# A change to a kernel

A Trainium2 kernel in raw Bass. Each change is traced through the code before it is run; then its result is given, and at the end why.

## The inputs

From the reference program:

~~~python
kernel_name = 'mk_early_fusion_d1_tok_img768_r4_4321bd'
~~~

The reference program's inputs, by name, type and shape:

~~~text
x: float32 [4, 3, 64, 64]
txt: float32 [4, 128, 192]
L0_tok_conv_w: float32 [192, 3, 4, 4]
L0_tok_conv_b: float32 [192]
L0_tok_k_w: float32 [96, 192]
L0_tok_k_b: float32 [96]
L0_tok_v_w: float32 [96, 192]
L0_tok_v_b: float32 [96]
L0_tok_q_w: float32 [96, 192]
L0_tok_q_b: float32 [96]
L0_tok_proj_w: float32 [192, 96]
L0_tok_proj_b: float32 [192]
L0_attn_Wqkv: float32 [192, 576]
L0_attn_bqkv: float32 [576]
L0_attn_Wb1: float32 [192, 128]
L0_attn_Wb2: float32 [128, 60]
L0_attn_temperature: float32 [1]
L0_attn_Wproj: float32 [192, 192]
L0_attn_bproj: float32 [192]
L0_attn_ln_w: float32 [192]
L0_attn_ln_b: float32 [192]
L0_attn_mn_w: float32 [16]
L0_attn_mn_b: float32 [16]
L0_ffn_router_w: float32 [8, 192]
L0_ffn_w1: float32 [8, 512, 192]
L0_ffn_w2: float32 [8, 192, 512]
~~~

## The kernel

This version passes the check below. Parts that the changes do not touch are left out, as marked.

~~~python
from contextlib import ExitStack
from math import log, prod
import concourse.bass as bass
from concourse import mybir
ALU = mybir.AluOpType
ACT = mybir.ActivationFunctionType
F32 = mybir.dt.float32
F16 = mybir.dt.float16
BF16 = mybir.dt.bfloat16
I32 = mybir.dt.int32
U32 = mybir.dt.uint32
AX_X = mybir.AxisListType.X
P = 128
B = 4
NI = 256
D = 192
DC = D // 2
KD = 96
NP1 = 3 * 4 * 4 + 1
CT = 3
T = B * CT
IT = NI // P
H = 12
DH = D // H
SLOT = 4 * DH
HG = P // SLOT
G = H // HG
GB = G // 2
VS = 64.0
FS = 4.0
HIDDEN = -1e30
VE = DH + 1
R = 128
E = 8
FI = 512
MC = FI // P
NS = T * 2 + E - 1
NSP = NS + 1
LEAD = 7
STEP = 8
LAG = 2
assert (NS - LEAD) % STEP == 0
WIN = STEP + LAG
WINDOWS = [0] + list(range(LEAD - LAG, NS - LAG, STEP))
assert WIN * 3 < 32 and LEAD <= WIN
NTOK = T * P
WS = 256.0
RS = 64.0
# ... lines 49 to 52 left out
XW = W2L + MC * D
STG = 2048
EPS = 1e-5
PI = 3.141592653589793
RSQRT_MAGIC = float(0x5F3759DF)
NO_TOKEN = 100000.0
def build(nc, A, x2_dram, y_dram, out):
    with ExitStack() as ctx:
        def sb(name, shape, dt=F32):
            return ctx.enter_context(nc.sbuf_tensor(name, shape, dt))
        def sem(name):
            return ctx.enter_context(nc.semaphore(name))
        bank = [ctx.enter_context(nc.psum_tensor(f"bank{i}", [P, 512], F32)) for i in range(8)]
        def parts_of(name, *shapes):
# ... lines 67 to 69 left out
            for shape, n in zip(shapes, sizes):
                view = whole[0:shape[0], at_:at_ + n]
                names = "abc"[:len(shape) - 1]
                if len(names) > 1:
                    view = view.rearrange("p (" + " ".join(names) + ") -> p " + " ".join(names), **dict(zip(names, shape[1:])))
                views.append(view)
# ... lines 76 to 100 left out
        before = sb("before", [P, P])
# ... lines 102 to 177 left out
        def carve(words):
            at[0] += words
            return late[:, at[0] - words:at[0]]
# ... lines 181 to 187 left out
        pow8 = sb("pow8", [1, WIN])
        packf = sb("packf", [1, len(WINDOWS), WIN])
        packs = sb("packs", [1, len(WINDOWS), 2])
        packi = sb("packi", [1, len(WINDOWS), 2], I32)
        expert = sb("expert", [1, len(WINDOWS)], I32)
        imp = sb("imp", [P, E])
        gate = sb("gate", [P, 2, T])
# ... lines 195 to 295 left out
        s_w_high = sem("w_high")
        s_w_low = sem("w_low")
        s_iota_ready = sem("iota_ready")
        s_ls_ready = sem("ls_ready")
# ... lines 300 to 310 left out
        s_rows_ready = sem("rows_ready")
        s_expert_ready = sem("expert_ready")
        s_xg_clear = sem("xg_clear")
        s_gathered = [sem(f"gathered{i}") for i in range(4)]
        s_scattered = [sem(f"scattered{i}") for i in range(4)]
        s_xe_mm = sem("xe_mm")
        s_xe_ready = sem("xe_ready")
# ... lines 318 to 331 left out
        PT = T - CT
        rows_at = {8: 0}
        st_count = lambda t: t // CT * 2 + t % CT
        def turns(lag, n):
            order = [("tr", 0), ("tr", 1)]
            for t in range(T + 2):
                order += [("tr", t + 2)] * (t + 2 < T) + [("o", t - lag)] * (0 <= t - lag < n)
            return {k: n for n, k in enumerate(order)}
        use0, use1 = turns(4, PT), turns(5, PT - 2)
        parts = {"w1a": (FI, P, W1H, W1L), "w1b": (FI, P, W1BH, W1BL), "w2": (MC * D, P, W2H, W2L)}
        jobs = [(k, e0) for k in parts for e0 in range(0, E, STG // parts[k][0])]
        FIRST = 4
        staging = [late[:, n * STG:(n + 1) * STG] if n < FIRST else early[:, n % 2 * STG:(n % 2 + 1) * STG] for n in range(len(jobs))]
        high_at = {0: 4, 3: 5, 5: 6, 8: 7}
        low_at = {2: 4, 5: 5, 7: 6}
        def staged(n, half=None):
            kind, e0 = jobs[n]
            width, _rows, high, low = parts[kind]
            ne = STG // width
            es = slice(0, ne) if half is None else slice(half * ne // 2, (half + 1) * ne // 2)
            wx_ = by_expert[:, e0 + es.start:e0 + es.stop, :]
            return (staging[n][:, 0:ne * width].rearrange("p (e c) -> p e c", c=width)[:, es, :],
                    wx_[:, :, high:high + width], wx_[:, :, low:low + width])
        def twice(t, n):
            return eb[:, t % 2, n * D:(n + 1) * D].rearrange("p (h e) -> p h e", e=DH).unsqueeze(2).broadcast_to([P, H, 2, DH])
        def half_of(t, n, low):
            heads = qk[:, t, n * H:(n + 1) * H]
            if n == 0:
                return heads[:, :, 2 * low:2 * low + 2, :]
            return heads.rearrange("p h (a b) e -> p h a b e", b=2)[:, :, :, low, :]
# ... lines 362 to 365 left out
        def _(sp):
            for dst, src in ((cwb, A["cwb"]), (wtok, A["wtok"]), (btok, A["btok"]), (unit, A["unit"]), (pjt, A["pjt"]), (pjb, A["pjb"])):
                sp.dma_start(dst[:], src).then_inc(s_tok_loaded, 16)
            sp.dma_start(xp1, A["xp1"]).then_inc(s_img_loaded, 16)
            def weights(n):
                kind, e0 = jobs[n]
                width = parts[kind][0]
                cols = STG // width * width
                w = A[kind][:, e0 * width:e0 * width + cols]
                if kind == "w1b":
                    for r in range(2):
                        sp.dma_start(staging[n][r * 64:(r + 1) * 64, 0:cols], w).then_inc(s_w_loaded[n], 16)
                else:
                    sp.dma_start(staging[n][:, 0:cols], w).then_inc(s_w_loaded[n], 16)
            weights(0)
            for b in range(B):
                sp.dma_start(h[:, CT * b + IT, :], A["txt"][b]).then_inc(s_txt_loaded, 16)
# ... lines 383 to 386 left out
            for n in range(1, FIRST):
                weights(n)
            sp.wait_ge(s_wqhigh_ready, 2)
            sp.wait_ge(s_biaslow_ready, 1)
            for v in range(2):
                sp.dma_start(w_half[D - P + v:D - P + v + 1, 1, 1, 0:3 * D], bias_half[:, v, :]).then_inc(s_bias_placed, 16)
            sp.wait_ge(s_himg_mm, B)
            for n in range(FIRST, len(jobs)):
                if n >= FIRST + 2:
                    sp.wait_ge(s_w_low, n - 1)
                weights(n)
            for b in range(B):
                sp.wait_ge(s_xhi_ready, 2 * (b + 1))
# ... lines 400 to 402 left out
            for k in range(4):
                sp.wait_ge(s_scattered[k], 16 * len(range(k, NS, 4)))
            for b in range(B):
                for k in range(2):
                    r0 = k * NTOK + b * CT * P
                    sp.dma_start(yt[k][:, b * CT:(b + 1) * CT, :], y_dram[r0:r0 + CT * P, :].rearrange("(c p) d -> p c d", p=P)).then_inc(s_y_loaded[k][b], 16)
            for b in range(B):
# ... lines 410 to 413 left out
        def _(pool):
            step = [0]
            def link(ins):
                step[0] += 1
                ins.then_inc(s_pool_step, 1)
                pool.wait_ge(s_pool_step, step[0])
# ... lines 420 to 425 left out
            pool.memset(ln_fs[:], log(FS)).then_inc(s_pool_step, 1)
            step[0] = 7
            pool.wait_ge(s_pool_step, 7)
            for m in (ident, ident16, ident_b):
                pool.affine_select(out=m[:], in_=m[:], compare_op=ALU.not_equal, fill=1.0, base=0,
                                   pattern=[[-1, P]], channel_multiplier=1).then_inc(s_const_ready, 1)
            pool.affine_select(out=hidden[:], in_=hidden[:], compare_op=ALU.is_ge, fill=0.0, base=-1,
                               pattern=[[-1, P]], channel_multiplier=1).then_inc(s_const_ready, 1)
            pool.affine_select(out=before[:], in_=before[:], compare_op=ALU.is_ge, fill=0.0, base=-1,
                               pattern=[[1, P]], channel_multiplier=-1).then_inc(s_const_ready, 1)
            link(pool.affine_select(out=headmask[:], in_=headmask[:], compare_op=ALU.is_ge, fill=0.0, base=0,
                                    pattern=[[0, G], [-SLOT, HG], [0, VE]], channel_multiplier=1))
            pool.affine_select(out=headmask[:], in_=headmask[:], compare_op=ALU.is_ge, fill=0.0, base=SLOT - 1,
                               pattern=[[0, G], [SLOT, HG], [0, VE]], channel_multiplier=-1).then_inc(s_const_ready, 1)
            for dst, pattern, base, mul in ((iota_e, [[1, E]], -E, 0), (iota_p, [[1, P]], 0, 0), (iota_p16, [[1, P]], 0, 0),
                                            (row1, [[0, 1]], 1, 1), (choice1, [[1, 2 * T]], 1, 0)):
                pool.iota(dst[:], pattern, base=base, channel_multiplier=mul, allow_small_or_imprecise_dtypes=True).then_inc(s_iota_ready, 1)
            pool.wait_ge(s_wqhigh_ready, 2)
            pool.tensor_tensor(bias_half[:, 1, :], bq, bias_half[:, 0, :], ALU.subtract).then_inc(s_biaslow_ready, 1)
            pool.tensor_tensor(w_half[:, 1, 0, :], wq[:, 0, :], w_half[:, 0, 0, :], ALU.subtract).then_inc(s_wqlow_ready, 1)
            pool.tensor_tensor(w_half[0:D - P, 1, 1, :], wq[0:D - P, 1, :], w_half[0:D - P, 0, 1, :], ALU.subtract).then_inc(s_wqlow_ready, 1)
            def x_low(t):
                pool.wait_ge(s_xhigh_ready, 2 * (t + 1))
                pool.tensor_tensor(xs[:, t % 2, P:2 * P], xn[:, t % 2, 0:P], xs[:, t % 2, 0:P], ALU.subtract).then_inc(s_xlow_ready, 1)
                pool.tensor_tensor(xs[:, t % 2, P + D:2 * D], xn[:, t % 2, P:D], xs[:, t % 2, 2 * P:P + D], ALU.subtract).then_inc(s_xlow_ready, 1)
            x_low(0)
            x_low(1)
            for t in range(T):
                if t + 2 < T:
                    x_low(t + 2)
                pool.wait_ge(s_fhigh_ready, 2 * t + 2)
                if t == 0:
                    pool.wait_ge(s_w_low, FIRST)
                pool.tensor_tensor(half_of(t, 1, 1), twice(t, 1), half_of(t, 1, 0), ALU.subtract).then_inc(s_klow_ready, 1)
            def gated_values(b):
                w = slice(b * CT * H, (b + 1) * CT * H)
                g_ = gate1[:].rearrange("p t h -> p (t h)")[:, w]
                pool.tensor_tensor(v32[:, w, :], v32[:, w, :], g_.unsqueeze(2).broadcast_to([P, CT * H, DH]), ALU.mult).then_inc(s_gated, 1)
            def values_low(b):
                w = slice(b * CT * H, (b + 1) * CT * H)
                pool.wait_ge(s_vhigh_ready, b + 1)
                pool.tensor_tensor(vg[:, w, 1, 0:DH], v32[:, w, :], vg[:, w, 0, 0:DH], ALU.subtract).then_inc(s_vg_ready, 1)
            def rows_low(b):
                pool.wait_ge(s_xhi_ready, 2 * (b + 1))
                xrow, xf = xr[:, b % 2 * CT:(b % 2 + 1) * CT, :], x2[:, b % 2, :, :]
                pool.tensor_tensor(xrow[:, :, P:2 * P], xf[:, :, 0:P], xrow[:, :, 0:P], ALU.subtract).then_inc(s_xlo_ready, 1)
                pool.tensor_tensor(xrow[:, :, P + D:2 * D], xf[:, :, P:D], xrow[:, :, 2 * P:P + D], ALU.subtract).then_inc(s_xlo_ready, 1)
            def state_low(t):
                pool.wait_ge(s_sthigh_ready, st_count(t) + 1)
                pool.tensor_tensor(st_half[:, t % 2, 1, :], state[:], st_half[:, t % 2, 0, :], ALU.subtract).then_inc(s_state_ready, 1)
            def normed_heads(b):
                pool.wait_ge(s_rstd_ready, b + 1)
                pool.tensor_tensor(o[:, b % 2], o[:, b % 2], nwt[:, 1, :].unsqueeze(2).broadcast_to([P, CT * H, DH]), ALU.mult).then_inc(s_ohat_ready, 1)
            pool.wait_ge(s_gated, 1)
            pool.wait_ge(s_vg_ready, 1)
            state_low(0)
            for t in range(1, T):
                if t < B:
                    pool.wait_ge(s_at_mm, 2 * t + 1)
                    gated_values(t)
                if t % CT == 2 and t // CT + 1 < B:
                    pool.wait_ge(s_at_mm, 2 * t + 1)
                    values_low(t // CT + 1)
                if t % CT < 2:
                    state_low(t)
                if t % CT == 0:
                    normed_heads(t // CT - 1)
                if t - 2 in rows_at:
                    pool.wait_ge(s_at_mm, 2 * t + 1)
                    rows_low(rows_at[t - 2])
            for b in range(1, B):
                rows_low(b)
            def gather(i):
                if i >= 4:
                    pool.wait_ge(s_xe_mm, i - 3)
                pool.indirect_dma_start(xg[:, i % 4, :], None, x2_dram, bass.IndirectOffsetOnAxis(ap=tok_row[:, i:i + 1], axis=0),
                                        bounds_check=NTOK - 1, oob_is_err=False).then_inc(s_gathered[i % 4], 16)
            def scatter(i):
                pool.wait_ge(s_y_ready, i + 1)
                pool.indirect_dma_start(y_dram, bass.IndirectOffsetOnAxis(ap=dst_row[:, i:i + 1], axis=0), ye[:, i % 4, :], None,
                                        bounds_check=2 * NTOK - 1, oob_is_err=False).then_inc(s_scattered[i % 4], 16)
            pool.wait_ge(s_rank_mm, 1)
            pool.wait_ge(s_xg_clear, 1)
            for k in range(2):
                pool.wait_ge(s_x2_stored[k], 16 * B // 2)
            pool.wait_ge(s_rows_ready, 2)
            for i in range(4):
                gather(i)
            for i in range(NS + 3):
                if i + 4 < NSP:
                    gather(i + 4)
                if i >= 3:
                    scatter(i - 3)
        @block.tensor
        def _(pe):
            pe.wait_ge(s_tok_loaded, 96)
            for i in range(3):
                w = slice(i * KD, (i + 1) * KD)
                o_ = bank[0][0:KD, i * NP1:(i + 1) * NP1]
                pe.matmul(o_, wtok[:, 0, w], cwb[:, 0, :], start=True, stop=False)
                pe.matmul(o_, wtok[:, 1, w], cwb[:, 1, :], start=False, stop=False)
                mm = pe.matmul(o_, btok[:, w], unit[:], start=False, stop=True)
            mm.then_inc(s_axt_mm, 1)
            pe.wait_ge(s_axt_ready, 1)
            pe.matmul(bank[1][0:NP1, 0:NP1], axt[:, 1, :], axt[:, 0, :], start=True, stop=True).then_inc(s_setup_mm, 1)
            pe.matmul(bank[2][0:NP1, 0:D], axt[:, 2, :], pjt, start=True, stop=False)
            pe.matmul(bank[2][0:NP1, 0:D], unit[:], pjb, start=False, stop=True).then_inc(s_setup_mm, 1)
            pe.wait_ge(s_img_loaded, 16)
            pe.wait_ge(s_mt_ready, 1)
            for i in range(2):
                if i:
                    pe.wait_ge(s_g_ready, i)
                pe.matmul(bank[7][0:NP1, :], mt[:], xp1[:, i * 512:(i + 1) * 512], start=True, stop=True).then_inc(s_g_mm, 1)
            def scores(b):
                pe.wait_ge(s_g_ready, b // 2 + 1)
                if b >= 2:
                    pe.wait_ge(s_prob_ready, IT * (b - 1))
                else:
                    pe.wait_ge(s_axt_ready, 1)
                    pe.wait_ge(s_mt_ready, 1)
                for n in range(IT):
                    q0 = b * NI + n * P
                    mm = pe.matmul(bank[b % 2][:, n * NI:(n + 1) * NI], xp1[:, q0:q0 + P], gsb[:, b * NI:(b + 1) * NI], start=True, stop=True)
                mm.then_inc(s_score_mm, 1)
            def values(i):
                pe.wait_ge(s_wv_ready, 1)
                if i >= 2:
                    pe.wait_ge(s_vp_ready, i - 1)
                for n in range(IT):
                    m0 = (i * IT + n) * P
                    mm = pe.matmul(bank[5 + i % 2][:, n * D:(n + 1) * D], xp1[:, m0:m0 + P], wv, start=True, stop=True)
                mm.then_inc(s_vp_mm, 1)
            def prob_t(b):
                pe.wait_ge(s_prob_ready, IT * (b + 1))
                if b == 0:
                    pe.wait_ge(s_const_ready, 6)
                    pe.wait_ge(s_wv_ready, 1)
                if b >= 2:
                    pe.wait_ge(s_pT_ready, b - 1)
                for n in range(IT):
                    for j in range(IT):
                        mm = pe.transpose(bank[2 + b % 2][:, j * NI + n * P:j * NI + (n + 1) * P], prob[:, b % 2, n, j * P:(j + 1) * P], ident[:])
                mm.then_inc(s_pT_mm, 1)
            def himg(b):
                pe.wait_ge(s_pT_ready, b + 1)
                if b == 0:
                    pe.wait_ge(s_vp_ready, B)
                if b >= 2:
                    pe.wait_ge(s_himg_ready, IT * (b - 1))
                for n in range(IT):
                    for j in range(IT):
                        mm = pe.matmul(bank[5 + b % 2][:, n * D:(n + 1) * D], probT[:, b % 2, j, n * P:(n + 1) * P], vs[:, b * IT + j, :],
                                       start=(j == 0), stop=(j == IT - 1))
                mm.then_inc(s_himg_mm, 1)
            scores(0)
            scores(1)
            for i in range(B):
                values(i)
            prob_t(0)
            prob_t(1)
            pe.wait_ge(s_attn_loaded, 16 * 11)
# ... lines 587 to 630 left out
            def projected(out_, t, c0, c1):
                x_, w = xT[:, t % 2], w_half[:, :, :, c0:c1]
                pe.matmul(out_, x_[:, 0], w[:, 0, 0], start=True, stop=False)
                pe.matmul(out_, x_[:, 1], w[:, 0, 0], start=False, stop=False)
                pe.matmul(out_, x_[:, 0], w[:, 1, 0], start=False, stop=False)
                pe.matmul(out_, x_[:, 2], w[:, 0, 1], start=False, stop=False)
                return pe.matmul(out_, x_[0:D - P + 2, 3], w[0:D - P + 2, 1, 1], start=False, stop=True)
# ... lines 638 to 648 left out
            def values_hidden(t):
                if t >= 2:
                    pe.wait_ge(s_v_ready, t - 1)
                    pe.wait_ge(s_g1_ready, t - 1)
                projected(bank[4 + t % 2][:, 0:D + R + E], t, 2 * D, 3 * D + R + E).then_inc(s_vb_mm, 1)
            def hidden_t(t):
                pe.wait_ge(s_g1_ready, t + 1)
                if t >= 1:
                    pe.wait_ge(s_gT_ready, t)
                pe.transpose(bank[6][:, 0:P], g1[:, t % 2, :], ident[:]).then_inc(s_gT_mm, 1)
            def params(t):
                pe.wait_ge(s_gT_ready, t + 1)
                if t >= 1:
                    pe.wait_ge(s_pr_ready, t)
                else:
                    pe.wait_ge(s_wpr_ready, 2)
                pe.matmul(bank[7][:, 0:4 * H], g1T[:, t % 2, :], wb2[:], start=True, stop=True).then_inc(s_pr_mm, 1)
# ... lines 666 to 748 left out
            def outputs_t(t):
                b, c = divmod(t, CT)
                pe.wait_ge(s_t0_free, use0["o", t])
                pe.wait_ge(s_ohat_ready, b + 1)
                for j in range(2):
                    mm = pe.transpose(bank[0][0:DC, j * P:(j + 1) * P],
                                      o[:, b % 2, c * H:(c + 1) * H, :].rearrange("p h e -> p (h e)")[:, j * DC:(j + 1) * DC], ident[:])
                mm.then_inc(s_t0_full, 1)
            def project(t):
                pe.wait_ge(s_t0_free, use0["o", t] + 1)
                pe.wait_ge(s_t1_free, use1["o", t])
                if t == 0:
                    pe.wait_ge(s_wpr_ready, 2)
                for j in range(2):
                    mm = pe.matmul(bank[1][:, 0:D + E], oT[0:DC + j, t % 2, j, :], wp[0:DC + j, j, :], start=(j == 0), stop=(j == 1))
                mm.then_inc(s_t1_full, 1)
# ... lines 765 to 788 left out
            def last_outputs_t(i):
                mm = None
                for j in range(2):
                    c0 = i % 2 * 2 * P + j * P
                    mm = pe.transpose(bank[2 + i // 2][0:DC, c0:c0 + P],
                                      o[:, (B - 1) % 2, i * H:(i + 1) * H, :].rearrange("p h e -> p (h e)")[:, j * DC:(j + 1) * DC], ident[:])
                return mm
            def project_to(place, rows):
                mm = None
                for j in range(2):
                    mm = pe.matmul(place, rows[0:DC + j, j, :], wp[0:DC + j, j, :], start=(j == 0), stop=(j == 1))
                return mm
            def column(bk, n):
                return bank[bk][:, n * (D + E):(n + 1) * (D + E)]
            pe.wait_ge(s_atlow_ready, 4 * T)
            pe.wait_ge(s_t0_free, use0["o", PT - 1] + 1)
            project_to(column(5, 0), oT[:, (PT - 2) % 2])
            project_to(column(5, 1), oT[:, (PT - 1) % 2]).then_inc(s_pair_proj, 1)
            pe.wait_ge(s_ohat_ready, B)
            last_outputs_t(0)
            last_outputs_t(1).then_inc(s_last_oT_mm, 1)
            pe.wait_ge(s_last_oT, 1)
            project_to(column(4, 0), oT[:, 0])
            project_to(column(4, 1), oT[:, 1]).then_inc(s_last_proj, 1)
            pe.wait_ge(s_ohat_ready, B + 1)
            last_outputs_t(2).then_inc(s_last_oT_mm, 1)
            pe.wait_ge(s_last_oT, 2)
            pe.wait_ge(s_t1_free, len(use1))
            project_to(column(1, 0), oT[:, 2]).then_inc(s_last_proj, 1)
            def keep_busy(n):
                for _ in range(n):
                    pe.matmul(bank[6][:, 256:512], ident16[:], w_half[:, 0, 0, 0:256], start=False, stop=False, skip_group_check=True)
            keep_busy(40)
            pe.wait_ge(s_sel_ready, 1)
            pe.wait_ge(s_ones_ready, 1)
            mv_ = selsum.rearrange("p t e -> p (t e)")
            pe.matmul(bank[0][:, 0:T * E], before[:], mv_, start=True, stop=True)
            pe.matmul(bank[0][:, T * E:2 * T * E], ones[:], mv_, start=True, stop=True).then_inc(s_rank_mm, 1)
            keep_busy(50)
            pe.wait_ge(s_colb_ready, 2)
            for n in range(2 * T):
                if n % E == 0:
                    pe.wait_ge(s_onehot_ready, n // E + 1)
                mm = pe.matmul(bank[2][:, 0:2 * NSP], cola[:, n, :], colb[:, n, :, :].rearrange("p v j -> p (v j)"), start=(n == 0), stop=(n == 2 * T - 1))
            mm.then_inc(s_src_mm, 1)
            pe.wait_ge(s_pb_ready, 1)
            pe.matmul(bank[5][:, 0:T * E], ones[:], pb.rearrange("p t e -> p (t e)"), start=True, stop=True).then_inc(s_imp_mm, 1)
            def rows_t(i, k, rnd, first=False):
                pe.wait_ge(s_gathered[k], 16 * (rnd + 1))
                if not first:
                    pe.wait_ge(s_xe_ready, i - 1)
                ps = bank[k % 2][:, 0:3 * P // 2].bitcast(F16)
                for j in range(3):
                    mm = pe.transpose(ps[:, j * P:(j + 1) * P], xg[:, k, j * P:(j + 1) * P], ident16[:])
                mm.then_inc(s_xe_mm, 1)
            def weights(n, count=WIN):
                word = pe.value_load(expert[0:1, bass.ds(n, 1)], min_val=0, max_val=8 ** WIN - 1)
                return [wx[:, bass.ds(pe.snap(((word >> 3 * k) & 7) * XW), XW)] for k in range(count)]
            def up(i, k, w, first=False):
                pe.wait_ge(s_xe_ready, i + 1)
                if not first:
                    pe.wait_ge(s_high_ready, i - 1)
                k %= 2
                o_ = bank[2 + k][:, :]
                pe.matmul(o_, xe[:, k, 0:P], w[:, W1H:W1H + FI], start=True, stop=False)
                pe.matmul(o_, xe[:, k, P:2 * P], w[:, W1H:W1H + FI], start=False, stop=False)
                pe.matmul(o_, xe[:, k, 0:P], w[:, W1L:W1L + FI], start=False, stop=False)
                pe.matmul(o_, xe[:, k, 2 * P:3 * P], w[:, W1BH:W1BH + FI], start=False, stop=False)
                pe.matmul(o_, xe[:, k, 2 * P:3 * P], w[:, W1BL:W1BL + FI], start=False, stop=True).then_inc(s_up_mm, 1)
            def act_t(i, k, first=False):
                pe.wait_ge(s_low_ready, i + 1)
                if not first:
                    pe.wait_ge(s_actT_high, i)
                    pe.wait_ge(s_actT_low, i)
                k %= 2
                for v, half in enumerate((acth, actl)):
                    ps = bank[6 + v][:, 0:FI // 2].bitcast(F16)
                    for m in range(MC):
                        mm = pe.transpose(ps[:, m * P:(m + 1) * P], half[:, k, m * P:(m + 1) * P], ident16[:])
                mm.then_inc(s_actT_mm, 1)
            def down(i, k, w, first=False):
                pe.wait_ge(s_actT_high, i + 1)
                pe.wait_ge(s_actT_low, i + 1)
                if not first:
                    pe.wait_ge(s_y_ready, i - 1)
                k %= 2
                o_ = bank[4 + k][:, 0:D]
                for m in range(MC):
                    c = slice(m * P, (m + 1) * P)
                    d = m * D
                    pe.matmul(o_, actT[:, k, 0, c], w[:, W2H + d:W2H + d + D], start=(m == 0), stop=False)
                    pe.matmul(o_, actT[:, k, 1, c], w[:, W2H + d:W2H + d + D], start=False, stop=False)
                    mm = pe.matmul(o_, actT[:, k, 0, c], w[:, W2L + d:W2L + d + D], start=False, stop=(m == MC - 1))
                mm.then_inc(s_down_mm, 1)
            pe.wait_ge(s_w_low, len(jobs))
            pe.wait_ge(s_expert_ready, 1)
            rows_t(0, 0, 0, first=True)
            rows_t(1, 1, 0, first=True)
            w = weights(0, LEAD)
            up(0, 0, w[0], first=True)
            rows_t(2, 2, 0)
            up(1, 1, w[1], first=True)
            act_t(0, 0, first=True)
            for i in range(LAG, LEAD):
                rows_t(i + 1, (i + 1) % 4, (i + 1) // 4)
                up(i, i % 4, w[i])
                act_t(i - 1, i - 1)
                down(i - LAG, (i - LAG) % 4, w[i - LAG], first=(i < 4))
            with pe.Fori(0, (NS - LEAD) // STEP) as j:
                w = weights(j + 1)
                for k in range(LEAD, LEAD + STEP):
                    i = STEP * j + k
                    rows_t(i + 1, (k + 1) % 4, STEP // 4 * j + (k + 1) // 4)
                    up(i, k % 4, w[k - LEAD + LAG])
                    act_t(i - 1, k - 1)
                    down(i - LAG, (k - LAG) % 4, w[k - LEAD])
            act_t(NS - 1, NS - 1)
            w = weights(len(WINDOWS) - 1)
            for i in range(NS - LAG, NS):
                down(i, i % 4, w[i - WINDOWS[-1]])
        @block.scalar
        def _(act):
            def weights_high(n):
                w, high, _low = staged(n)
                act.wait_ge(s_w_loaded[n], 16 * (2 if jobs[n][0] == "w1b" else 1))
                act.activation(high, w, ACT.Copy, scale=WS).then_inc(s_w_high, 1)
            for dst, src_ in ((wq[0:DC, 0, 3 * D + R:], A["wr"][:, 0, :]), (wq[DC:P, 0, 3 * D + R:], A["wr"][0:P - DC, 1, :]),
                              (wq[0:D - P, 1, 3 * D + R:], A["wr"][P - DC:DC, 1, :]), (wq[D - P:P, 1, 3 * D + R:], A["wr"][P - DC:DC, 1, :])):
                act.dma_start(dst, src_).then_inc(s_wr_loaded, 16)
            act.wait_ge(s_setup_mm, 2)
            act.activation(wv, bank[2][0:NP1, 0:D], ACT.Copy).then_inc(s_wv_ready, 1)
            for i in range(2):
                act.wait_ge(s_g_mm, i + 1)
                act.activation(gsb[:, i * 512:(i + 1) * 512], bank[7][0:NP1, :], ACT.Copy).then_inc(s_g_ready, 1)
                if i == 0:
                    weights_high(0)
            weights_high(1)
            weights_high(2)
            for i in range(B):
                act.wait_ge(s_vp_mm, i + 1)
                act.activation(vs[:, i * IT:(i + 1) * IT, :].rearrange("p a d -> p (a d)"), bank[5 + i % 2][:, 0:IT * D], ACT.Copy).then_inc(s_vp_ready, 1)
            def softmax(b):
                act.wait_ge(s_nbias_ready, b + 1)
                if b >= 2:
                    act.wait_ge(s_pT_mm, b - 1)
                for n in range(IT):
                    i = b * IT + n
                    act.activation(prob[:, b % 2, n, :], bank[b % 2][:, n * NI:(n + 1) * NI], ACT.Exp, bias=nbias[:, i:i + 1],
                                   scale=KD ** -0.5, accum_out=rsum[:, i:i + 1]).then_inc(s_prob_ready, 1)
            def himg(b):
                act.wait_ge(s_himg_mm, b + 1)
                act.wait_ge(s_rinv_ready, b + 1)
                for n in range(IT):
                    i = b * IT + n
                    act.activation(h[:, b * CT + n, :], bank[5 + b % 2][:, n * D:(n + 1) * D], ACT.Copy, scale=rinv[:, i:i + 1]).then_inc(s_himg_ready, 1)
            softmax(0)
            softmax(1)
            weights_high(3)
            for b in range(B):
                himg(b)
                if b + 2 < B:
                    softmax(b + 2)
                if b == 1:
                    act.wait_ge(s_wq_ready, 5)
                    act.activation(w_half[:, 0, :, :], wq, ACT.Copy).then_inc(s_wqhigh_ready, 1)
                    act.wait_ge(s_bq_ready, 1)
                    act.activation(bias_half[:, 0, :], bq, ACT.Copy).then_inc(s_wqhigh_ready, 1)
            act.wait_ge(s_wpT_mm, 2)
            for j in range(2):
                act.activation(wpT[j][:, :, 0:DC + j], bank[7][0:DC, 2 * j * (DC + 1):2 * (j + 1) * (DC + 1)].rearrange("p (k n) -> p k n", k=2)[:, :, 0:DC + j],
                               ACT.Copy).then_inc(s_wpT_ready, 1)
            act.wait_ge(s_wpr_mm, 1)
            for j in range(2):
                act.activation(wp[0:DC + j, j, D:D + E], bank[7][0:DC + j, 400 + j * E:400 + (j + 1) * E], ACT.Copy).then_inc(s_wpr_ready, 1)
            def x_high(t):
                act.wait_ge(s_xn_ready, t + 1)
                if t >= 2:
                    act.wait_ge(s_xT_mm, t - 1)
                act.activation(xs[:, t % 2, 0:P], xn[:, t % 2, 0:P], ACT.Copy).then_inc(s_xhigh_ready, 1)
                act.activation(xs[:, t % 2, 2 * P:P + D], xn[:, t % 2, P:D], ACT.Copy).then_inc(s_xhigh_ready, 1)
            x_high(0)
            x_high(1)
            for t in range(T + 2):
# ... lines 972 to 993 left out
                if t < T:
                    act.wait_ge(s_f32_ready, t + 1)
                    if t == 0:
                        act.wait_ge(s_w_low, FIRST)
                    for n in range(2):
                        act.activation(half_of(t, n, 0), twice(t, n), ACT.Copy).then_inc(s_fhigh_ready, 1)
# ... lines 1000 to 1013 left out
            def scores_high(t, n):
                i, g0 = n % 2, n // 2 * GB
                act.wait_ge(s_at_mm, 2 * t + n // 2 + 1)
                act.activation(at_half[:, 0, i, g0:g0 + GB, :], bank[2 + n][:, 0:GB * P].rearrange("p (g l) -> p g l", g=GB), ACT.Relu).then_inc(s_athigh_ready, 1)
# ... lines 1018 to 1024 left out
            def values_high(b):
                act.wait_ge(s_gated, b + 1)
                act.activation(vg[:, b * CT * H:(b + 1) * CT * H, 0, 0:DH], v32[:, b * CT * H:(b + 1) * CT * H, :], ACT.Copy).then_inc(s_vhigh_ready, 1)
# ... lines 1028 to 1047 left out
            def state_high(t):
                act.wait_ge(s_state32, st_count(t) + 1)
                act.activation(st_half[:, t % 2, 0, :], state[:], ACT.Copy).then_inc(s_sthigh_ready, 1)
# ... lines 1051 to 1087 left out
            def silu(i, k, first=False):
                act.wait_ge(s_up_mm, i + 1)
                if not first:
                    act.wait_ge(s_low_ready, i - 1)
                    act.wait_ge(s_actT_mm, i - 1)
                act.activation(act32[:, k, :], bank[2 + k][:, :], ACT.Silu, scale=1.0 / WS).then_inc(s_act_ready, 1)
                act.activation(acth[:, k, :], bank[2 + k][:, :], ACT.Silu, scale=1.0 / WS).then_inc(s_high_ready, 1)
            def high_t(i, k, first=False):
                act.wait_ge(s_actT_mm, i + 1)
                if not first:
                    act.wait_ge(s_down_mm, i - 1)
                act.activation(actT[:, k, 0, :], bank[6][:, 0:FI // 2].bitcast(F16), ACT.Copy).then_inc(s_actT_high, 1)
            silu(0, 0, first=True)
            for i in range(1, LEAD):
                silu(i, i % 2, first=(i < 2))
                high_t(i - 1, (i - 1) % 2, first=(i < 3))
            with act.Fori(0, (NS - LEAD) // 4) as j:
                for k in range(LEAD, LEAD + 4):
                    silu(4 * j + k, k % 2)
                    high_t(4 * j + k - 1, (k - 1) % 2)
# ... lines 1108 to 1114 left out
        def _(dve):
            step = [0]
            def link(ins):
                step[0] += 1
                ins.then_inc(s_step, 1)
                dve.wait_ge(s_step, step[0])
            def after(ins):
                step[0] += 1
                ins.then_inc(s_step, 1)
                return step[0]
# ... lines 1125 to 1156 left out
            dve.tensor_copy(mt[:], bank[1][0:NP1, 0:NP1]).then_inc(s_mt_ready, 1)
            def weights_low(n, halves=(0, 1)):
                dve.wait_ge(s_w_high, n + 1)
                for half in halves:
                    w, high, low = staged(n, half)
                    ins = dve.scalar_tensor_tensor(out=low, in0=w, scalar=WS, in1=high, op0=ALU.mult, op1=ALU.subtract)
                if half == 1:
                    ins.then_inc(s_w_low, 1)
            def negmax(b):
                dve.wait_ge(s_score_mm, b + 1)
                i = b * IT
                link(dve.tensor_reduce(nmax[:, i:i + IT], bank[b % 2][:, :].rearrange("p (n m) -> p n m", n=IT), AX_X, ALU.max, negate=True))
                dve.tensor_scalar(nbias[:, i:i + IT], nmax[:, i:i + IT], KD ** -0.5, None, ALU.mult).then_inc(s_nbias_ready, 1)
            weights_low(0)
            negmax(0)
            negmax(1)
            def centred(values, mean, ready):
                heads = values.rearrange("p (h e) -> p h e", e=DH)
                link(dve.tensor_reduce(mean, heads, AX_X, ALU.add))
                dve.scalar_tensor_tensor(out=heads, in0=mean.unsqueeze(2).broadcast_to([values.shape[0], H, DH]), scalar=-1.0 / DH,
                                         in1=heads, op0=ALU.mult, op1=ALU.add).then_inc(ready, 1)
# ... lines 1178 to 1198 left out
            def weight_scales():
                for c in range(2):
                    n = after(dve.tensor_scalar(wq[:, c, 2 * D:3 * D], wq[:, c, 2 * D:3 * D], lnw[:, c:c + 1], VS, ALU.mult, ALU.mult))
                    dve.tensor_scalar(wq[:, c, 0:2 * D], wq[:, c, 0:2 * D], lnw[:, c:c + 1], FS, ALU.mult, ALU.mult).then_inc(s_wq_ready, 1)
                    dve.tensor_scalar(wp[0:DC, c, 0:D], wp[0:DC, c, 0:D], mnw[:, 0:1], None, ALU.mult).then_inc(s_wp_ready, 1)
                    dve.wait_ge(s_step, n)
                    centred(wq[:, c, 2 * D:3 * D], vmean[:, c, :], s_wq_ready)
            def moments(t, src):
                link(dve.bn_stats(stat[:, t, :], src))
                link(dve.bn_aggr(mv[:, t, :], stat[:, t, :]))
# ... lines 1209 to 1220 left out
            def prob_t(b):
                dve.wait_ge(s_prob_ready, IT * (b + 1))
                dve.reciprocal(rinv[:, b * IT:(b + 1) * IT], rsum[:, b * IT:(b + 1) * IT]).then_inc(s_rinv_ready, 1)
                dve.wait_ge(s_pT_mm, b + 1)
                if b >= 2:
                    dve.wait_ge(s_himg_mm, b - 1)
                dve.tensor_copy(probT[:, b % 2, :, :].rearrange("p a n -> p (a n)"), bank[2 + b % 2][:, :]).then_inc(s_pT_ready, 1)
            def image_moments(b):
                for n in range(IT):
                    dve.wait_ge(s_himg_ready, b * IT + n + 1)
                    moments(b * CT + n, h[:, b * CT + n, :])
            dve.wait_ge(s_txt_loaded, 16 * B)
            for b in range(B):
                moments(b * CT + IT, h[:, b * CT + IT, :])
            weights_low(1)
            weights_low(2, (0,))
            prob_t(0)
            prob_t(1)
            weights_low(2, (1,))
            weights_low(3)
            biases()
            negmax(2)
# ... lines 1243 to 1250 left out
            def normalize(t):
                if t >= 2:
                    dve.wait_ge(s_xlow_ready, 2 * (t - 1))
                dve.tensor_scalar(xn[:, t % 2, :], h[:, t, :], r12[:, t:t + 1], nmr[:, t:t + 1], ALU.mult, ALU.add).then_inc(s_xn_ready, 1)
            def x_t(t):
                dve.wait_ge(s_xT_mm, t + 1)
                if t >= 2:
                    dve.wait_ge(s_vb_mm, t - 1)
                ps = bank[t % 2][:, 0:3 * P // 2].bitcast(F16)
                dve.tensor_copy(xT[0:D - P, t % 2, 3, :], ps[0:D - P, 2 * P:3 * P])
                dve.tensor_copy(xT[:, t % 2, 0:3, :].rearrange("p c n -> p (c n)"), ps).then_inc(s_xT_ready, 1)
# ... lines 1262 to 1268 left out
            def queries_low(t):
                dve.wait_ge(s_fhigh_ready, 2 * t + 1)
                dve.tensor_tensor(half_of(t, 0, 1), twice(t, 0), half_of(t, 0, 0), ALU.subtract).then_inc(s_qlow_ready, 1)
# ... lines 1272 to 1293 left out
            def scores_low(t, n):
                i, g0 = n % 2, n // 2 * GB
                dve.wait_ge(s_athigh_ready, 4 * t + n + 1)
                dve.scalar_tensor_tensor(out=at_half[:, 1, i, g0:g0 + GB, :], in0=bank[2 + n][:, 0:GB * P].rearrange("p (g l) -> p g l", g=GB), scalar=0.0,
                                         in1=at_half[:, 0, i, g0:g0 + GB, :], op0=ALU.max, op1=ALU.subtract).then_inc(s_atlow_ready, 1)
# ... lines 1299 to 1323 left out
            def head_var(t):
                b, c = divmod(t, CT)
                dve.wait_ge(s_o_ready, t + 1)
                dve.tensor_reduce(nwt[:, 3 * (b % 2), c * H:(c + 1) * H], osq[:, t % 2], AX_X, ALU.add).then_inc(s_var_ready, 1)
# ... lines 1328 to 1357 left out
            def go_on(chain):
                next(chain, None)
            def finish(chain):
                for _ in chain:
                    pass
            def state_product(t):
                n = st_count(t)
                dve.wait_ge(s_state_mm, n + 1)
                if n:
                    dve.wait_ge(s_state_ready, n)
                dve.tensor_tensor(state[:], bank[7][:, 0:H * VE],
                                  headmask[:].rearrange("p g h e -> p (g h e)"), ALU.mult).then_inc(s_state32, 1)
# ... lines 1370 to 1374 left out
            def together(one, other):
                for _ in one:
                    go_on(other)
# ... lines 1378 to 1392 left out
            for t in range(T):
# ... lines 1394 to 1402 left out
                if t in low_at:
                    weights_low(low_at[t])
                if t + 1 < T:
                    head_var(t)
# ... lines 1407 to 1426 left out
            def bt(v, n=E):
                return v.unsqueeze(2).broadcast_to([P, T, n])
            def be(v):
                return v.unsqueeze(1).broadcast_to([P, T, E])
            def pair_rows():
                yield from pair_sum()
                yield from second_norm(1, B - 1)
# ... lines 1434 to 1468 left out
                yield from first_of(tmp, sel[:, 0, :, :])
                n = after(dve.scalar_tensor_tensor(out=pb, in0=sel[:, 0, :, :], scalar=-1e30, in1=ls, op0=ALU.mult, op1=ALU.add))
                yield
                dve.wait_ge(s_step, n)
                n = after(dve.tensor_reduce(mx, pb, AX_X, ALU.max))
                yield
                dve.wait_ge(s_step, n)
                n = after(dve.tensor_tensor(tmp, pb, bt(mx), ALU.is_equal))
                yield
                dve.wait_ge(s_step, n)
                yield from first_of(tmp, sel[:, 1, :, :])
                dve.tensor_tensor(selsum, sel[:, 0, :, :], sel[:, 1, :, :], ALU.add).then_inc(s_sel_ready, 1)
            def last_rows():
                n = after(dve.bn_stats(stat[:, T - 1, :], h[:, T - 1, :]))
                yield
                dve.wait_ge(s_step, n)
                for t in range(PT, T):
                    n = after(dve.bn_aggr(mv[:, t, :], stat[:, t, :]))
                yield
                dve.wait_ge(s_step, n)
                yield from second_norm(B - 1, B)
            chain = last_rows()
            together(selection(), chain)
            finish(chain)
            dve.tensor_tensor(ex, ls, bt(r2[:]), ALU.mult).then_inc(s_ls_ready, 1)
            dve.wait_ge(s_rank_mm, 1)
            link(dve.tensor_copy(tot, bank[0][:, T * E:2 * T * E].rearrange("p (t e) -> p e t", e=E)))
            flat = lambda v: v.rearrange("p e t -> p (e t)")
            link(dve.tensor_tensor_scan(flat(inc), flat(keep), flat(tot), 0.0, ALU.mult, ALU.add))
            n_tiles = after(dve.tensor_scalar(cnti[:], inc[:, :, T - 1], float(P - 1), None, ALU.add))
            n_before = after(dve.tensor_tensor(tot, inc, tot, ALU.subtract))
            dve.wait_ge(s_step, n_tiles)
            n_tiles = after(dve.tensor_scalar(cnti[:], cnti[:], 7, None, ALU.logical_shift_right))
            dve.wait_ge(s_step, n_before)
            n_before = after(dve.tensor_tensor(tmp, bank[0][:, 0:T * E].rearrange("p (t e) -> p t e", e=E), tot.rearrange("p e t -> p t e"), ALU.add))
            dve.wait_ge(s_step, n_tiles)
            link(dve.tensor_copy(cnt[:, 0, :], cnti[:]))
            link(dve.tensor_tensor_scan(cnt[:, 1, :], ones[:, 0:E], cnt[:, 0, :], 0.0, ALU.mult, ALU.add))
            link(dve.tensor_tensor(cnt[:, 2, :], cnt[:, 1, :], cnt[:, 0, :], ALU.subtract))
            link(dve.scalar_tensor_tensor(out=tmp, in0=be(cnt[:, 2, :]), scalar=float(P), in1=tmp, op0=ALU.mult, op1=ALU.add))
            both = [P, 2, T, E]
            link(dve.tensor_tensor(sel2, sel[:], tmp.unsqueeze(1).broadcast_to(both), ALU.mult))
            link(dve.tensor_reduce(slot[:], sel2, AX_X, ALU.add))
            link(dve.tensor_copy(sloti[:, 0, :], slot[:].rearrange("p k t -> p (k t)")))
            dve.tensor_scalar(sloti[:, 1, :], sloti[:, 0, :], 7, None, ALU.logical_shift_right)
            link(dve.tensor_scalar(sloti[:, 2, :], sloti[:, 0, :], P - 1, None, ALU.bitwise_and))
            dve.tensor_copy(slotf[:], sloti[:, 1:3, :]).then_inc(s_slot_ready, 1)
            dve.wait_ge(s_slot_ready, 1)
            dve.tensor_tensor(cole, iota_p[:, 0:NSP].unsqueeze(1).broadcast_to([P, 2 * T, NSP]),
                              slotf[:, 0, :].unsqueeze(2).broadcast_to([P, 2 * T, NSP]), ALU.is_equal).then_inc(s_cole_ready, 1)
            for n in range(2 * T // E):
                dve.tensor_tensor(cola[:, n * E:(n + 1) * E, :], iota_p16[:].unsqueeze(1).broadcast_to([P, E, P]),
                                  slotf[:, 1, n * E:(n + 1) * E].unsqueeze(2).broadcast_to([P, E, P]), ALU.is_equal).then_inc(s_onehot_ready, 1)
                if n == 0:
                    dve.wait_ge(s_cole_ready, 1)
                    dve.tensor_tensor(colb[:, :, 1, :], cole, choice1[:].unsqueeze(2).broadcast_to([P, 2 * T, NSP]), ALU.mult).then_inc(s_colb_ready, 1)
            link(dve.tensor_tensor(passed, cnt[0:1, 1, :].unsqueeze(1).broadcast_to([1, NSP, E]),
                                   iota_p[0:1, 0:NSP].unsqueeze(2).broadcast_to([1, NSP, E]), ALU.is_le))
            link(dve.tensor_reduce(expf[:], passed, AX_X, ALU.add))
            dve.wait_ge(s_src_mm, 1)
            link(dve.tensor_copy(src[:, 0:2, :].rearrange("p v j -> p (v j)"), bank[2][:, 0:2 * NSP]))
            link(dve.scalar_tensor_tensor(out=src[:, 2, :], in0=src[:, 1, :], scalar=float(P), in1=src[:, 0, :], op0=ALU.mult, op1=ALU.add))
            link(dve.tensor_scalar(src[:, 3, :], src[:, 0, :], 0.0, NO_TOKEN, ALU.is_equal, ALU.mult))
            link(dve.tensor_tensor(src[:, 2, :], src[:, 2, :], src[:, 3, :], ALU.add))
            dve.tensor_scalar(dst_row[:], src[:, 2, :], -float(P + 1), None, ALU.add).then_inc(s_rows_ready, 1)
            link(dve.tensor_scalar(src[:, 3, :], src[:, 2, :], float(NTOK + P + 1), -float(NTOK), ALU.is_ge, ALU.mult))
            link(dve.tensor_tensor(src[:, 3, :], src[:, 3, :], src[:, 2, :], ALU.add))
            dve.tensor_scalar(tok_row[:], src[:, 3, :], -float(P + 1), None, ALU.add).then_inc(s_rows_ready, 1)
            link(dve.tensor_scalar(expf[:], expf[:], float(E - 1), None, ALU.min))
            for n, i in enumerate(WINDOWS):
                ins = dve.tensor_tensor(packf[:, n, :], expf[:, i:i + WIN], pow8[:], ALU.mult)
            link(ins)
            link(dve.tensor_reduce(packs[:], packf[:].rearrange("p n (a k) -> p n a k", a=2), AX_X, ALU.add))
            link(dve.tensor_copy(packi[:], packs[:]))
            link(dve.tensor_scalar(packi[:, :, 1], packi[:, :, 1], 3 * WIN // 2, None, ALU.logical_shift_left))
            dve.tensor_tensor(expert[:], packi[:, :, 0], packi[:, :, 1], ALU.bitwise_or).then_inc(s_expert_ready, 1)
            dve.wait_ge(s_ex_ready, 1)
            link(dve.tensor_reduce(z, ex, AX_X, ALU.add))
            link(dve.reciprocal(rs, z))
            dve.tensor_tensor(pb, ex, bt(rs), ALU.mult).then_inc(s_pb_ready, 1)
            weights_low(len(jobs) - 1)
            def rows_t(i, k, first=False):
                dve.wait_ge(s_xe_mm, i + 1)
                if not first:
                    dve.wait_ge(s_up_mm, i - 1)
                dve.tensor_copy(xe[:, k, :], bank[k][:, 0:3 * P // 2].bitcast(F16)).then_inc(s_xe_ready, 1)
            def low(i, k, first=False):
                dve.wait_ge(s_high_ready, i + 1)
                if not first:
                    dve.wait_ge(s_actT_mm, i - 1)
                dve.tensor_tensor(actl[:, k, :], act32[:, k, :], acth[:, k, :], ALU.subtract).then_inc(s_low_ready, 1)
            def low_t(i, k, first=False):
                dve.wait_ge(s_actT_mm, i + 1)
                if not first:
                    dve.wait_ge(s_down_mm, i - 1)
                dve.tensor_copy(actT[:, k, 1, :], bank[7][:, 0:FI // 2].bitcast(F16)).then_inc(s_actT_low, 1)
            def result(i, k, rnd=None):
                dve.wait_ge(s_down_mm, i + 1)
                if rnd is not None:
                    dve.wait_ge(s_scattered[k], 16 * rnd)
                dve.tensor_scalar(ye[:, k, :], bank[4 + k % 2][:, 0:D], 1.0 / WS, None, ALU.mult).then_inc(s_y_ready, 1)
            rows_t(0, 0, first=True)
            rows_t(1, 1, first=True)
            dve.wait_ge(s_imp_mm, 1)
            dve.tensor_reduce(imp[:], bank[5][:, 0:T * E].rearrange("p (t e) -> p e t", e=E), AX_X, ALU.add).then_inc(s_imp_ready, 1)
            low(0, 0, first=True)
            rows_t(2, 0)
            low_t(0, 0, first=True)
            low(1, 1, first=True)
            for i in range(2, LEAD):
                rows_t(i + 1, (i + 1) % 2)
                low_t(i - 1, (i - 1) % 2, first=(i < 3))
                low(i, i % 2)
                result(i - 2, (i - 2) % 4, rnd=(i - 2) // 4 or None)
            with dve.Fori(0, (NS - LEAD) // 4) as j:
                for k in range(LEAD, LEAD + 4):
                    i = 4 * j + k
                    rows_t(i + 1, (k + 1) % 2)
                    low_t(i - 1, (k - 1) % 2)
                    low(i, k % 2)
                    result(i - 2, (k - 2) % 4, rnd=j + (k - 2) // 4)
            low_t(NS - 1, (NS - 1) % 2)
            for i in range(NS - 2, NS):
                result(i, i % 4, rnd=i // 4)
            dve.wait_ge(s_imp_ready, 1)
            link(dve.tensor_scalar(imp[:], imp[:], 0.1, 0.91, ALU.mult, ALU.add))
            for k, ek, bk in ((0, e1, b1), (1, e2, b2)):
                link(dve.tensor_tensor(ls, sel[:, k, :, :], ex, ALU.mult))
                link(dve.tensor_reduce(ek, ls, AX_X, ALU.add))
                link(dve.tensor_tensor(ls, sel[:, k, :, :], be(imp[:]), ALU.mult))
                link(dve.tensor_reduce(bk, ls, AX_X, ALU.add))
            link(dve.tensor_tensor(e1, e1, b2, ALU.mult))
            link(dve.tensor_tensor(e2, e2, b1, ALU.mult))
            link(dve.tensor_tensor(z, e1, e2, ALU.add))
            link(dve.reciprocal(rs, z))
            dve.tensor_tensor(gate[:, 0, :], e1, rs, ALU.mult).then_inc(s_gate_ready, 1)
            dve.tensor_tensor(gate[:, 1, :], e2, rs, ALU.mult).then_inc(s_gate_ready, 1)
            dve.wait_ge(s_gate_ready, 2)
            for b in range(B):
                ts = slice(b * CT, (b + 1) * CT)
                dve.wait_ge(s_first_scaled, (b + 1) * CT)
                link(dve.tensor_tensor(h[:, ts, :], yt[0][:, ts, :], h[:, ts, :], ALU.add))
                dve.wait_ge(s_y_loaded[1][b], 16)
                for t in range(b * CT, (b + 1) * CT):
                    dve.scalar_tensor_tensor(out=h[:, t, :], in0=yt[1][:, t, :], scalar=gate[:, 1, t:t + 1], in1=h[:, t, :],
                                             op0=ALU.mult, op1=ALU.add).then_inc(s_sum_ready, 1)
def kernel(**inputs):
    import numpy as np
    import concourse.bacc as _bacc
    from concourse.bass_utils import run_bass_kernel_spmd as _run
    a = {k: np.asarray(v) for k, v in inputs.items()}
    f32 = np.float32
    two = lambda w: np.ascontiguousarray(w.reshape(2, DC, -1).transpose(1, 0, 2))
    rest_twice = lambda w: np.stack([w[0:P], np.concatenate([w[P:D], w[P:D]], 0)], 1)
    unit = np.zeros((1, NP1), f32)
    unit[0, NP1 - 1] = 1.0
    x = a["x"].reshape(B, 3, 16, 4, 16, 4).transpose(1, 3, 5, 0, 2, 4).reshape(48, B * NI)
    wb2 = a["L0_attn_Wb2"].reshape(R, H, 5)
    lay = {
        "xp1": np.concatenate([x, np.ones((1, B * NI), f32)], 0),
        "cwb": two(np.concatenate([a["L0_tok_conv_w"].reshape(D, 48), a["L0_tok_conv_b"][:, None]], 1)),
        "wtok": two(np.concatenate([a["L0_tok_q_w"], a["L0_tok_k_w"], a["L0_tok_v_w"]], 0).T),
        "btok": np.concatenate([a["L0_tok_q_b"], a["L0_tok_k_b"], a["L0_tok_v_b"]])[None],
        "unit": unit,
        "pjt": a["L0_tok_proj_w"].T,
        "pjb": a["L0_tok_proj_b"][None],
        "txt": a["txt"],
        "wq": rest_twice(np.concatenate([a["L0_attn_Wqkv"], a["L0_attn_Wb1"]], 1)),
        "lnw": rest_twice(a["L0_attn_ln_w"][:, None])[:, :, 0],
        "lnb": rest_twice(a["L0_attn_ln_b"][:, None])[:, :, 0],
        "bqkv": a["L0_attn_bqkv"][None],
        "wb2": np.concatenate([wb2[:, :, i] for i in (0, 2, 1, 3)], 1),
        "wp": two(a["L0_attn_Wproj"]),
        "mnw": np.tile(a["L0_attn_mn_w"], DC // DH)[:, None],
        "mnb": np.tile(a["L0_attn_mn_b"], DC // DH)[:, None],
        "bproj": a["L0_attn_bproj"][None],
        "temp": np.broadcast_to(a["L0_attn_temperature"][None], (P, 1)),
        "wr": two(a["L0_ffn_router_w"].T),
        "w1a": a["L0_ffn_w1"].transpose(2, 0, 1).reshape(D, E * FI)[0:P],
        "w1b": a["L0_ffn_w1"].transpose(2, 0, 1).reshape(D, E * FI)[P:D],
        "w2": a["L0_ffn_w2"].transpose(2, 0, 1).reshape(MC, P, E, D).transpose(1, 2, 0, 3).reshape(P, E * MC * D),
    }
    nc = _bacc.Bacc("TRN2", target_bir_lowering=False, num_devices=1)
    arrays = {f"in_{k}": np.ascontiguousarray(v) for k, v in lay.items()}
    aps = {k: nc.dram_tensor(f"in_{k}", arrays[f"in_{k}"].shape, F32, kind="ExternalInput").ap() for k in lay}
    x2_dram = nc.dram_tensor("x2_rows", (NTOK, 2 * D), F16, kind="Internal").ap()
    y_dram = nc.dram_tensor("y_rows", (2 * NTOK, D), F32, kind="Internal").ap()
    out = nc.dram_tensor("out_0", (B, CT * P, D), F32, kind="ExternalOutput").ap()
# ... lines 1657 to 1660 left out
~~~

## The check

Each version is built for the chip and then run in the instruction-level simulator with its race detector on. The run must end, and the outputs must be finite and agree with the reference within bounds. A version can fail by a data race, a semaphore race, a deadlock, NaN or inf, wrong values, a read of memory that it has not written, or a refusal by the build. The simulator fills memory that was never written with NaN and refuses most reads of bytes that still belong to an earlier tile.

## Change 1, to the kernel above

~~~diff
--- before.py
+++ after.py
@@ -503,7 +503,7 @@
             def scatter(i):
                 pool.wait_ge(s_y_ready, i + 1)
                 pool.indirect_dma_start(y_dram, bass.IndirectOffsetOnAxis(ap=dst_row[:, i:i + 1], axis=0), ye[:, i % 4, :], None,
-                                        bounds_check=2 * NTOK - 1, oob_is_err=False).then_inc(s_scattered[i % 4], 16)
+                                        bounds_check=2 * NTOK - 1, oob_is_err=False, compute_op=ALU.add).then_inc(s_scattered[i % 4], 16)
             pool.wait_ge(s_rank_mm, 1)
             pool.wait_ge(s_xg_clear, 1)
             for k in range(2):
~~~

### Trace

1. The diff has one hunk, in `scatter(i)` on the Pool queue. It adds `compute_op=ALU.add` to the indirect DMA that writes `y_dram` at the rows in `dst_row[:, i:i + 1]` from `ye[:, i % 4, :]`. No semaphore, bound, shape or index changes. The new access is a read of the destination rows of `y_dram` before each write.

2. Is the operation legal on this queue? The DMA is issued by `pool.indirect_dma_start`, so the software path generates its descriptors. The Trainium skill's page on DMA ties per-element accumulate to that path. Source `ye` comes from `dve.tensor_scalar(ye[:, k, :], ...)` and the destination is declared `(2 * NTOK, D), F32`. No operand rule shown refuses an fp32 add into HBM, so nothing points to a refusal by the build.

3. Are the destination indices unique? Each selected pair (choice, token) gets its own slot: `tmp` adds the prefix rank within the expert, the rank of earlier tiles and 128 times the expert's first slot tile. The matmul of `cola` and `colb` recovers the choice and partition per slot. `dst_row` is the recovered partition value plus P times the recovered choice value, which already holds the tile (`k * T + t + 1`), minus 129, so it names `k * NTOK + t * 128 + p`.
   With T = 12 there are 2 × 12 × 128 = 3072 pairs and 2 × NTOK = 3072 rows. Each row is named once over the whole run. Empty slots get `NO_TOKEN` = 100000, beyond `bounds_check=2 * NTOK - 1` = 3071, and with `oob_is_err=False` they are dropped. No duplicate sums and no row is added to twice.

4. Run the scatter loop. `for i in range(NS + 3)` calls `scatter(i - 3)` from i = 3, with NS = 24 + 8 - 1 = 31. First trip: `scatter(0)` waits `s_y_ready >= 1`, reads `ye[:, 0, :]` and raises `s_scattered[0]` by 16. Middle: `scatter(15)` waits 16 and uses slot 3. Last: i = 33 gives `scatter(30)`, waits 31 and uses slot 2.
   Slot reuse is held by `dve.wait_ge(s_scattered[k], 16 * rnd)`: `result(4, 0)` has rnd 1 and waits 16, and result 30 has rnd 7 and waits 112. Slot 2 has completed scatters 2, 6, ..., 26 by then, which is seven times 16. The count is unchanged and no wait deadlocks.

5. Could two accumulates in flight collide? Scatters 0 to 3 may overlap, because nothing in `scatter` waits on an earlier scatter's completion. The skill warns that an accumulate reads its destination and writes it later, so another access to the same bytes between the two can be lost. Step 3 shows that different scatters name disjoint rows, so no actual byte conflict follows. The tensor-wide appearance of the addresses leaves only a small doubt about the race detector.

6. What does the first accumulate read? `y_dram` is `nc.dram_tensor("y_rows", (2 * NTOK, D), F32, kind="Internal").ap()`, with no input array behind it. The printed writer is `scatter`; the other printed use is the load `sp.dma_start(yt[k][:, b * CT:(b + 1) * CT, :], y_dram[r0:r0 + CT * P, :]...)`, after all `s_scattered` counts. The printed clearing wait, `s_xg_clear`, is named for `xg`, not for `y_dram`. Before the change a plain copy defined each row without an earlier value, so no initial clear was needed. Some SP and Pool lines are left out; the printed lines show no clear of `y_dram` and no wait for one.

7. Follow the value. For scatter 0, a valid row r receives `y_dram[r] + ye[p, 0, :]`. The old row was never written, and the simulator fills such memory with NaN, so NaN plus a finite result is NaN. This holds for all 3072 rows, each named once with an unwritten previous value.
   SP then loads these rows into `yt[0]` and `yt[1]`. DVE adds `yt[0]` into `h` and `scalar_tensor_tensor` adds `gate * yt[1]`. Carried through these lines, a NaN would reach every token row of the sum behind the output. Finite gates do not remove it.

8. Weighing: index uniqueness, buffer reuse and legality close in steps 2 to 5. The unwritten destination is certain on every schedule, since no ordering of the scatters supplies an initial value. The cause is a read of unwritten memory. As that memory is represented by NaN and the DMA adds onto it, the forecast is that NaN turns up on the way to the output; reporting it as an unwritten read is the nearest alternative.

Verdict before the run: it produces NaN or inf (chance of passing: 4 in 100).

### Result

The version produced NaN or inf.

~~~text
NonfiniteError: y_rows has 73728 nan elements, 100%
~~~

## Trying a fix

Steps 6 and 7 found this fault. In NonfiniteError, the name y_rows is `y_dram`, and 73728 = 384 × 192, the elements of one SP load of `CT * P` rows; 100% are NaN. The repair supplies zeros, through `xg` before its first gather, ahead of every accumulate.

~~~diff
--- before.py
+++ after.py
@@ -312,4 +312,5 @@
         s_expert_ready = sem("expert_ready")
         s_xg_clear = sem("xg_clear")
+        s_y_clear = sem("y_clear")
         s_gathered = [sem(f"gathered{i}") for i in range(4)]
         s_scattered = [sem(f"scattered{i}") for i in range(4)]
@@ -507,4 +508,8 @@
             pool.wait_ge(s_rank_mm, 1)
             pool.wait_ge(s_xg_clear, 1)
+            link(pool.memset(xg[:, 0, :], 0.0))
+            for n in range(2 * T):
+                pool.dma_start(y_dram[n * P:(n + 1) * P, :], xg[:, 0, :].bitcast(F32)).then_inc(s_y_clear, 16)
+            pool.wait_ge(s_y_clear, 16 * 2 * T)
             for k in range(2):
                 pool.wait_ge(s_x2_stored[k], 16 * B // 2)
~~~

The 24 DMAs write 128 disjoint rows each, covering all 3072, and `s_y_clear` at 384 precedes both `gather(0)`, which reuses the zeroed slot, and every scatter. `link` orders the memset first. Each row then receives zero plus one result. No buffer is added, only one semaphore. The remaining risks are the F16 slot viewed as F32, whose 384 elements become 192, and a race report between overlapping accumulates. Chance of passing: 82 in 100.

The patched version passed the check.

The run confirms that zeroed rows remove the NaN and that the unordered accumulates draw no race report; it was not run on a chip. The patch cures the fault and keeps the accumulate. Its price is that `gather(0)` now waits for all 24 clearing DMAs. The first writer of `xg` is left out, so whether the added memset is needed was not tested alone.

## Why change 1 failed

The rule comes from the Trainium skill's DMA page: an accumulating DMA reads its destination and writes it later, so each row needs a value before its first add. Before the change, the plain copy set each row whatever it held, and that protected these lines.

A chip would be harmed too: the sum would include whatever those rows of `y_dram` held, finite or not. That is not run.

The trace in hindsight. Steps 6 and 7 decided it and hold up to the SP load, where the NaN was reported. The recount holds as well: 31 scatters, `scatter(30)` at i = 33, seven earlier completions on slot 2 giving 112, and 3072 pairs for 3072 rows.

Step 3 leans on left-out lines, since the writer of `colb[:, :, 0, :]` is not printed. Step 6 had to allow for a clear of `y_dram` on a left-out line; the 100% NaN count settles that. The build accepted the accumulate, which closes step 2. Step 5's doubt about the race detector is settled by the patched version, which passed with up to four neighbouring scatters still unordered among themselves.

To carry over. When a DMA store is changed to accumulate, check who writes every destination row before the first add; an internal DRAM buffer that a plain copy fully defined may have no initial value.
